# A change to a kernel

A Trainium2 kernel in raw Bass. Each change is traced through the code before it is run; then its result is given, and at the end why.

## The inputs

From the reference program:

~~~python
kernel_name = 'mk_conv_preact_d4_conv_nchw8_r2_9cd7cc'
~~~

The reference program's inputs, by name, type and shape:

~~~text
x: float32 [16, 8, 256, 256]
L1_conv_ln_gamma: float32 [128]
L1_conv_ln_beta: float32 [128]
L1_conv_in_proj_w: float32 [512, 128]
L1_conv_conv_w: float32 [256, 1, 4]
L1_conv_conv_b: float32 [256]
L1_conv_x_proj_w: float32 [72, 256]
L1_conv_dt_proj_w: float32 [256, 8]
L1_conv_dt_proj_b: float32 [256]
L1_conv_A_log: float32 [256, 32]
L1_conv_D: float32 [256]
L1_conv_out_proj_w: float32 [128, 256]
L2_conv_weight: float32 [8, 8, 3, 3]
L2_conv_bias: float32 [8]
L3_conv_weight: float32 [8, 8, 3, 3]
L3_conv_bias: float32 [8]
~~~

## The kernel

This version passes the check below. Parts that the changes do not touch are left out, as marked.

~~~python
from contextlib import ExitStack
import concourse.bass as bass
from concourse import mybir
F32 = mybir.dt.float32
BF16 = mybir.dt.bfloat16
ALU = mybir.AluOpType
ACT = mybir.ActivationFunctionType
P = 128
B, C, H, W = 16, 8, 256, 256
R = 4
TH, TW = H // R, W // R
L = TH * TW
BAND = H // (P // C)
NB = H // BAND
BANDS = BAND // R
T = 512
NC = L // T
TROWS = T // TW
CB = T // W
DI = 256
NH = DI // P
S = 32
DTR = 8
TAPS = 4
PAD = TAPS - 1
XR = 2 * S + DTR
ER = 2 * 3 * C
BORDER = -2.0
EPS = 1e-5
H_RING, HC_RING = 3, 3
AHEAD = 4
C_GROUP, C_RING = 1, 4
A_RING = 3
U_RING = 4
B_RING = 2
POOL_U = [2, 6, 9, 11, 14, 17, 19, 22, 25, 27]
DVE_U = [s for s in range(S) if s not in POOL_U]
ND, NP = len(DVE_U), len(POOL_U)
U_AHEAD = sum(s < U_RING for s in POOL_U)
LAG = 4
GS = 5
LOG_EXP = "natural_log_exp_and_others"
CENTER, VAR, OUT = 0, 3, 5
X_AT, Z_AT = ((6, 6, 7, 7), (9, 9, 10, 10)), ((12,), (14,))
XPROJ, DT_AT = (17, 17), ((21,), (23,))
CENTERED, RSTD, SCALE, LAYER_NORM = 0, 2, 1, 4
COPY_X, COPY_Z, SILU = (6, 9), (11, 13), 13
GATE, STORE_X2, BASE = 2, OUT + 1, 8
SPLIT_HI, SPLIT_REST, SPLIT_MID, SPLIT_LO, STORE_C, MOVE_PARTS = 16, 17, 18, 19, 18, 20
SPLUS_IN, SOFTPLUS, SUM_DT, DT_X, NEXT_G1 = (20, 22), 23, (23, 24), (25, 27), 30
PLACES = ((15, 16, 19, 22), (24, 25, 26, 27), (28, 30, S + 2, S + 2))
CONV_AT = {}
for n, places in enumerate((((1, 0), (1, 1), (1, 2), (2, 0), (2, 1), (2, 2), (3, 0), (3, 1)),
                            ((4, 0), (4, 1), (4, 2), (5, 0), (5, 1), (5, 2), (6, 0), (7, 0)))):
    for k, (c, place) in enumerate(places):
        CONV_AT[n, k] = [c * S + s for s in PLACES[place]]
MEAN_AT = {"joint": (0, 23), "z1": (3, 29), "x1": (6, 24)}
VAR_AT = {"joint": (0, 27), "z1": (4, 0), "x1": (6, 27)}
DIL_SLOTS, STORE_ROWS = (6, 8, 10, 12, 14, 16, 18), 21
PAD_PARTS = 4
PAD_NORM = ("joint", "z1")
PADDED_AT = ((0, 30), (4, 4))
EDGES_AT = ((1, 2), (4, 8))
LOAD_Z = (0, STORE_X2 + 1)
RAW_STATS, Z_STATS, X1_STATS = (0, 6), (0, 14), (6, 17)
X1_LOAD = (6, BASE + 1)
RAW, Z0, Z1, X1 = range(4)
NORMS = {"raw_first": (RAW, RAW + 1), "x1_first": (X1, X1 + 1), "joint": (RAW, Z0 + 1), "z1": (Z1, Z1 + 1),
         "x1": (X1, X1 + 1), "z0_last": (Z0, Z0 + 1), "z1_last": (Z1, Z1 + 1)}
def tensor_extras(c, s):
    at_state = {("center", c): [CENTER], ("var", c): [VAR], ("out", c): [OUT, OUT], ("xproj", c): XPROJ}
    for half in range(NH):
        at_state["x", c, half] = X_AT[half]
        at_state["z", c, half] = Z_AT[half]
        at_state["dt", c, half] = DT_AT[half]
    work = [(part, use) for use, states in at_state.items() for part, at in enumerate(states) if at == s]
    for (n, k), states in CONV_AT.items():
        work += [(part, ("conv", n, k)) for part, at in enumerate(states) if at == c * S + s]
    for name in MEAN_AT:
        if MEAN_AT[name] == (c, s):
            work.append((0, ("gn_mean", name)))
        if VAR_AT[name] == (c, s):
            work.append((0, ("gn_var", name)))
    return work
def n_parts(use):
    return {"x": TAPS, "conv": 4, "conv_last": 4, "out": NH, "out_last": NH, "xproj": NH}.get(use[0], 1)
def bank_of(use):
    return 0 if use[0] in ("center", "var", "x", "z", "xproj", "dt") else 1
FIRST_USES = [("gn_mean", "raw_first"), ("gn_var", "raw_first"), ("gn_mean", "x1_first"), ("gn_var", "x1_first"),
              ("center", -1), ("var", -1), ("x", -1, 0), ("x", -1, 1), ("z", -1, 0), ("z", -1, 1), ("xproj", -1),
              ("dt", -1, 0), ("dt", -1, 1)]
BODY_USES = [use for c in range(NC) for s in range(S) for part, use in tensor_extras(c, s)
             if part == n_parts(use) - 1]
LAST_USES = ([("out_last", 0), ("gn_mean", "z0_last"), ("gn_var", "z0_last")] + [("conv_last", 0, k) for k in range(NC)]
             + [("gn_mean", "z1_last"), ("gn_var", "z1_last")] + [("conv_last", 1, k) for k in range(NC)])
BY_BANK = [[[use for use in uses if bank_of(use) == bank] for uses in (FIRST_USES, BODY_USES, LAST_USES)]
           for bank in range(2)]
def build(nc, x, scan_w, conv_w, const, out):
    x1_dram = nc.dram_tensor("x1_dram", (C, TH, R, R, TW), F32, kind="Internal").ap()
    x2_dram = nc.dram_tensor("x2_dram", (TH, P, TW), F32, kind="Internal").ap()
    bc_dram = nc.dram_tensor("bc_dram", (2, 2 * S, T), F32, kind="Internal").ap()
    with ExitStack() as ctx:
        def sb(name, shape, dt=F32):
            return ctx.enter_context(nc.sbuf_tensor(name, shape, dt))
        def ps(name, shape):
            return ctx.enter_context(nc.psum_tensor(name, shape, F32))
        def sem(name):
            return ctx.enter_context(nc.semaphore(name))
# ... lines 109 to 123 left out
        d_diag = sb("d_diag", [P, NH, P])
        a_neg = sb("a_neg", [P, NH * S])
        gamma = sb("gamma", [P, 1])
        beta = sb("beta", [P, 1])
# ... lines 128 to 132 left out
        vmax = sb("vmax", [P, R, W + 2])
        x1 = sb("x1", [P, L])
        z = sb("z", [P, L])
        padded = sb("padded", [P, NB + 2, W + 2])
# ... lines 137 to 142 left out
        g_log = sb("g_log", [P, 4])
        g_rstd = sb("g_rstd", [P, 4])
        g_shift = sb("g_shift", [P, 4])
        halo = sb("halo", [P, 4])
        spare = sb("spare", [P, 1])
        g1 = sb("g1", [P, T])
        x2 = sb("x2", [P, 2, T])
        u_ln = sb("u_ln", [P, PAD + T])
        cen = sb("cen", [P, T])
        xz = sb("xz", [P, 2, NH, T])
        rstd, sq = xz[:, 0, 0], xz[:, 0, 1]
        xc = sb("xc", [P, NH, T])
        zs = sb("zs", [P, 2, NH, T])
        dt = sb("dt", [P, 2, NH, T])
        dtx = sb("dtx", [P, 2, NH, T])
        parts = sb("parts", [S, 3, T], BF16)
        bc_rows = dt_rows = cen
        b_parts = sb("b_parts", [3 * S, 2, T], BF16)
        u_in = sb("u_in", [P, U_RING, NH, T])
        b_sb = sb("b_sb", [P, B_RING, T])
        h = sb("h", [P, H_RING, NH, T])
        hc = sb("hc", [P, HC_RING, NH, T])
        c_sb = sb("c_sb", [P, C_RING, C_GROUP, T])
        carry = sb("carry", [P, NH, S])
        proj_ps = ps("proj_ps", [P, T])
        side_ps = ps("side_ps", [P, T])
        b_ps = ps("b_ps", [P, T])
        a_ps = ps("a_ps", [P, A_RING, T])
        y_ps = ps("y_ps", [P, NH, T])
        weights_in = sem("weights_in")
        edge_zero = sem("edge_weights_zero")
        select_in = sem("select_in")
        setup_v = sem("setup_v")
        setup_a = sem("setup_a")
        setup_p = sem("setup_p")
        proj_filled = sem("proj_ps_filled")
        proj_emptied = sem("proj_ps_emptied")
        side_filled = sem("side_ps_filled")
        side_emptied = sem("side_ps_emptied")
        raw_in = sem("raw_in")
        dil = sem("dilation_steps")
        x1_rows_out = sem("x1_rows_out")
        x1_in = sem("x1_patch_in")
        st = sem("group_stats")
        gs = sem("group_norm_steps")
        ga = sem("group_rstd")
        g1_done = sem("g1_done")
        base_done = sem("x1_plus_g1")
        x2_out = sem("x2_chunk_out")
        z_in = sem("z_in")
        padded_done = sem("padded_done")
        edge_in = [sem(f"edge_rows_in{k}") for k in range(2)]
        stored = sem("stored")
        carry_u = sem("u_tail_kept")
        rstd_done = sem("rstd_done")
        scaled = sem("token_scaled")
        u_done = sem("u_ln_done")
        silu_done = sem("silu_done")
        hi_done = sem("part_hi")
        rest_done = sem("rest_in_psum")
        mid_done = sem("part_mid")
        parts_in = sem("parts_moved")
        exp_done = sem("dt_exp")
        ln_done = sem("dt_ln")
        dt_done = sem("dt_done")
        dtx_done = sem("dtx_done")
        b_cast = sem("b_broadcast")
        c_stored = sem("c_rows_stored")
        c_in = [sem(f"c_group_in{r}") for r in range(C_RING)]
        u_made = sem("state_input_by_vector")
        pu_made = sem("state_input_by_pool")
        b_in = [sem(f"b_row_in{r}") for r in range(B_RING)]
        a_made = sem("decay")
        h_done = sem("h_done")
        kept = sem("carry_kept")
        hc_done = sem("hc_done")
        summed = sem("y_summed")
        gated = sem("y_gated")
        block = ctx.enter_context(nc.Block())
        def used(b, *use):
            first, body, last = BY_BANK[bank_of(use)]
            if use in first:
                return first.index(use) + 1
            if use in last:
                return len(first) + B * len(body) + last.index(use) + 1
            return b * len(body) + len(first) + body.index(use) + 1
        def read(b, *use):
            return used(b, *use) + 1
        def norm_number(b, name):
            if name in ("raw_first", "x1_first"):
                return ("raw_first", "x1_first").index(name)
            if name in ("z0_last", "z1_last"):
                return 2 + 3 * B + ("z0_last", "z1_last").index(name)
            return b * 3 + 2 + ("joint", "z1", "x1").index(name)
        def chunk(b, c, n=1):
            return (b * NC + (c + 1)) * n
        def state(b, c, s, n=1):
            return (b * (NC * S) + (c * S + s + 1 + AHEAD)) * n
        def start_ahead(engine, *semaphores, n=1):
            for semaphore in semaphores:
                engine.sem_inc(semaphore, AHEAD * n)
        def made_by_vector(b, c, s):
            return (b * NC + c) * ND + DVE_U.index(s) + 1 + AHEAD
        def made_by_pool(b, j):
            return b * (NC * NP) + j + 1 + AHEAD
        def pool_index(c, s):
            return c * NP + POOL_U.index(s)
        def b_loads(b, j):
            return (b * (NC * NP) + j) // B_RING * 16 + 16
        def kept_state(b, c, s):
            return b * ((NC - 1) * S) + (c * S + s + 1)
        def behind(c, s, n):
            at = c * S + s - n
            return at // S, at % S
        def ring_at(n, ring):
            whole = NC * S // ring * ring
            return n % ring if n < whole else n - whole
        def last_user(c, s, ring):
            n = c * S + s
            at = n - 1
            while ring_at(at % (NC * S), ring) != ring_at(n, ring):
                at -= 1
            return at
        def a_slot(s_at, half):
            n = s_at * NH + half
            return n % A_RING if n < UNITS - UNITS % A_RING else n - (UNITS - UNITS % A_RING)
        def a_free(b, c, s, half):
            n = (c * S + s) * NH + half
            slot, at = a_slot(c * S + s, half), n - 1
            while a_slot(at % UNITS // NH, at % NH) != slot:
                at -= 1
            return b * UNITS + at + 1 + AHEAD * NH
        def c_loads(b, c, k):
            return ((b * NC + c) * GROUPS + k) // C_RING * 16 + 16
        N_WEIGHTS = 33
        UNITS, GROUPS = NC * S * NH, S // C_GROUP
        SETUP_V = 4 + NH + TAPS + 2 * (9 + 6)
        SETUP_P = 7
        DIL_AT = [4 + 6 * (k + 1) + 1 + (k == BANDS - 1) for k in range(BANDS)]
        DIL = DIL_AT[-1]
        @block.sync
        def _(sp):
            def load(dst, src):
                sp.dma_start(dst, src).then_inc(weights_in, 16)
# ... lines 287 to 294 left out
            for half in range(NH):
# ... lines 296 to 300 left out
                load(d_skip[:, half:half + 1], scan_w["d"][rows, :])
                load(a_neg[:, half * S:(half + 1) * S], scan_w["a_log"][rows, :])
            load(w_dt[2 * S:, :], scan_w["dt_proj_t"])
            load(gamma[:, :], scan_w["gamma"])
# ... lines 305 to 310 left out
            for n in range(2):
                with nc.allow_non_contiguous_dma(reason="a few weights, once"):
                    load(w_edge[n][0:ER // 2, 0:C * R:R], conv_w[f"above{n}"])
                    load(w_edge[n][ER // 2:ER, P - C * R + R - 1:P:R], conv_w[f"below{n}"])
                load(w_edge[n][ER:ER + 1, :], conv_w[f"bias{n}"])
            sp.dma_start(x1[0:3 * S, :], const["select"]).then_inc(select_in, 16)
            def load_raw(image):
                img = x[bass.ds(image, 1)].rearrange("o c (g r) w -> (o c g) (r w)", r=BAND)
                sp.dma_start(raw[:, 1:BAND + 1, :], img).then_inc(raw_in, 16)
                sp.dma_start(raw[1:P, 0:1, :], img[0:P - 1, (BAND - 1) * W:]).then_inc(raw_in, 16)
                sp.dma_start(raw[0:P - 1, BAND + 1:, :], img[1:P, 0:W]).then_inc(raw_in, 16)
            def store_x1_rows(number, k):
                sp.wait_ge(dil, number * DIL + DIL_AT[k])
                sp.dma_start(x1_dram.rearrange("c (g l) r q w -> l (c g) r (q w)", l=BANDS)[k],
                             vmax[:, :, 0:W]).then_inc(x1_rows_out, 16)
            def load_x1(number):
                sp.wait_ge(x1_rows_out, number * (BANDS * 16) + BANDS * 16)
                for ch in range(C):
                    sp.dma_start(x1[ch * R * R:(ch + 1) * R * R, :].rearrange("p (t w) -> p t w", w=TW),
                                 x1_dram[ch].rearrange("t r q w -> (r q) t w")).then_inc(x1_in, 16)
            def move_parts(b, c):
                sp.wait_ge(proj_emptied, read(b, "xproj", c))
                for k in range(3):
                    if k == 2:
                        sp.wait_ge(c_stored, chunk(b, c + 1, 16))
                    sp.dma_start(b_parts[k * S:(k + 1) * S, (c + 1) % 2, :], parts[:, k, :]).then_inc(parts_in, 16)
            def store_c(b, c):
                sp.wait_ge(hi_done, chunk(b, c + 1))
                sp.dma_start(bc_dram[(c + 1) % 2], bc_rows[0:2 * S, :]).then_inc(c_stored, 16)
            def load_c(b, c, k):
                if k >= C_RING:
                    sp.wait_ge(hc_done, state(b, c, (k - C_RING) * C_GROUP + C_GROUP - 1))
                first = S + k % GROUPS * C_GROUP
                rows = bc_dram[(c + k // GROUPS) % 2, first:first + C_GROUP, :]
                sp.dma_start(c_sb[:, k % C_RING], rows.partition_broadcast(P)).then_inc(c_in[k % C_RING], 16)
            def load_b(b, j):
                if j >= B_RING:
                    sp.wait_ge(pu_made, made_by_pool(b, j - B_RING))
                row = POOL_U[j % NP]
                sp.dma_start(b_sb[:, j % B_RING, :],
                             bc_dram[j // NP % 2, row:row + 1, :].partition_broadcast(P)).then_inc(b_in[j % B_RING], 16)
            def store_x2(b, use):
                c = use[1]
                sp.wait_ge(side_emptied, read(b, *use))
                if c == 1:
                    sp.wait_ge(z_in, b * (BANDS * 16) + BANDS * 16)
                at = (c - 1) % NC
                sp.dma_start(x2_dram[at * TROWS:(at + 1) * TROWS].rearrange("t p w -> p t w"),
                             x2[:, (c + 1) % 2].rearrange("p (t w) -> p t w", w=TW)).then_inc(x2_out, 16)
            def load_z(b):
                sp.wait_ge(x2_out, chunk(b, 0, 16) + 16)
                for k in range(BANDS):
                    sp.dma_start(z[k * C * R:(k + 1) * C * R, :].rearrange("p (g w) -> p g w", g=NB),
                                 z_source(k)).then_inc(z_in, 16)
            def z_source(k):
                return x2_dram.rearrange("t p w -> t (p w)").rearrange("(g l) (m v) -> l m g v", l=BANDS, v=W)[k]
            def load_edge(b, n, k, conv="conv"):
                if k < 2:
                    sp.wait_ge(padded_done, (b * 2 + n) * PAD_PARTS + PAD_PARTS)
                else:
                    sp.wait_ge(side_filled, used(b, conv, n, k - 2))
                for dw in range(3):
                    sp.dma_start(edge[dw * C:(dw + 1) * C, k % 2, :].rearrange("p (g w) -> p g w", w=W),
                                 padded[P - C * R + R - 1:P:R, CB * k:CB * (k + 1), dw:dw + W]).then_inc(edge_in[k % 2], 16)
                    sp.dma_start(edge[(3 + dw) * C:(4 + dw) * C, k % 2, :].rearrange("p (g w) -> p g w", w=W),
                                 padded[0:C * R:R, CB * k + 2:CB * (k + 1) + 2, dw:dw + W]).then_inc(edge_in[k % 2], 16)
            def store_output(b, image, conv="conv"):
                sp.wait_ge(side_emptied, read(b, conv, 1, NC - 1))
                for k in range(BANDS):
                    for r in range(R):
                        rows = raw[k * C * R + r:(k + 1) * C * R:R, 1:BAND + 1, :]
                        sp.dma_start(out_rows(image, k * R + r), rows).then_inc(stored, 16)
            def out_rows(image, r):
                return out[bass.ds(image, 1)].rearrange("o c (g r) w -> r (o c) g w", r=BAND)[r]
# ... lines 385 to 446 left out
        def _(pool):
# ... lines 448 to 455 left out
            def scale_tokens(b, c):
                pool.wait_ge(rstd_done, chunk(b, c + 1))
                pool.tensor_tensor(cen[:, :], cen[:, :], rstd[:, :], ALU.mult).then_inc(scaled, 1)
            def make_base(b, c):
                pool.wait_ge(g1_done, chunk(b, c + 1))
                pool.wait_ge(x2_out, chunk(b, c, 16) + 16)
                at = (c + 1) % NC
                pool.tensor_tensor(x2[:, at % 2], x1[:, at * T:(at + 1) * T], g1[:, :], ALU.add).then_inc(base_done, 1)
            def softplus_sum(b, c, half):
                pool.wait_ge(ln_done, chunk(b, c + 1))
                pool.tensor_tensor(dt[:, (c + 1) % 2, half], xz[:, 0, half], xz[:, 1, half],
                                   ALU.add).then_inc(dt_done, 1)
            def dt_times_x(b, c, half):
                pool.wait_ge(dt_done, chunk(b, c + 1, NH) - (NH - 1 - half))
                pool.wait_ge(silu_done, chunk(b, c + 1))
                at = (c + 1) % 2
                pool.tensor_tensor(dtx[:, at, half], dt[:, at, half], xc[:, half], ALU.mult).then_inc(dtx_done, 1)
            def add_dilated(number, k):
                last = number * DIL + DIL_AT[k]
                pool.wait_ge(dil, last - 1)
                pool.tensor_tensor(vmax[:, :, 0:W].rearrange("p r (q w) -> p r q w", q=R),
                                   norm[:, 1:R + 1, 1:W + 1].rearrange("p r (w q) -> p r q w", q=R),
                                   raw[:, k * R + 1:(k + 1) * R + 1, :].rearrange("p r (w q) -> p r q w", q=R),
                                   ALU.add).then_inc(dil, 1)
            def make_u(b, c, s):
                j = pool_index(c, s)
                if s == POOL_U[0]:
                    pool.wait_ge(dtx_done, chunk(b, c, NH))
                pool.wait_ge(b_in[j % B_RING], b_loads(b, j))
                if c or s >= U_RING:
                    pool.wait_ge(h_done, state(b, *behind(c, s, U_RING), NH))
                pool.tensor_tensor(u_in[:, s % U_RING], dtx[:, c % 2],
                                   b_sb[:, j % B_RING:j % B_RING + 1, :].broadcast_to([P, NH, T]),
                                   ALU.mult).then_inc(pu_made, 1)
            for k in range(BANDS):
                add_dilated(0, k)
            pool.wait_ge(g1_done, 1)
            pool.tensor_tensor(x2[:, 0], x1[:, 0:T], g1[:, :], ALU.add).then_inc(base_done, 1)
            scale_tokens(0, -1)
            for half in range(NH):
                softplus_sum(0, -1, half)
            for half in range(NH):
                dt_times_x(0, -1, half)
            start_ahead(pool, hc_done, pu_made)
            for s in range(U_RING):
                if s in POOL_U:
                    make_u(0, 0, s)
            with pool.Fori(0, B) as b:
                for c in range(NC):
                    for s in range(S):
                        if s % C_GROUP == 0:
                            k = s // C_GROUP
                            pool.wait_ge(c_in[k % C_RING], c_loads(b, c, k))
                        pool.wait_ge(h_done, state(b, c, s, NH))
                        pool.wait_ge(summed, state(b, 0, last_user(c, s, HC_RING)))
                        pool.tensor_tensor(hc[:, ring_at(c * S + s, HC_RING)], h[:, ring_at(c * S + s, H_RING)],
                                           c_sb[:, s // C_GROUP % C_RING, s % C_GROUP:s % C_GROUP + 1, :].broadcast_to([P, NH, T]),
# ... lines 513 to 517 left out
                        for half in range(NH):
                            if s == SUM_DT[half]:
                                softplus_sum(b, c, half)
                            if s == DT_X[half]:
                                dt_times_x(b, c, half)
                        if (s + U_RING) % S in POOL_U:
                            make_u(b, *behind(c, s, -U_RING))
                        if 1 <= c <= BANDS and s == DIL_SLOTS[-1]:
                            add_dilated(b + 1, c - 1)
        @block.scalar
        def _(act):
            act.preload_act_table_set(LOG_EXP)
            act.wait_ge(weights_in, N_WEIGHTS * 16)
            act.activation(a_neg[:, :], a_neg[:, :], ACT.Exp).then_inc(setup_a, 1)
            act.wait_ge(select_in, 16)
            for k, s in enumerate(DVE_U):
                made = act.activation(select[:, k * P:(k + 1) * P], x1[0:3 * S, s * P:(s + 1) * P], ACT.Copy)
            made.then_inc(setup_a, 1)
            act.wait_ge(setup_v, 1)
            def group_rstd(b, name):
                lo, hi = NORMS[name]
                act.wait_ge(side_filled, used(b, "gn_var", name))
                act.activation(g_log[:, lo:hi], side_ps[:, 0:hi - lo], ACT.Ln, bias=eps_col[:, :]).then_inc(side_emptied, 1)
                act.wait_ge(side_emptied, read(b, "gn_var", name))
                act.activation(g_rstd[:, lo:hi], g_log[:, lo:hi], ACT.Exp, scale=-0.5).then_inc(ga, 1)
            def centered(b, c):
                act.wait_ge(proj_filled, used(b, "center", c))
                act.wait_ge(c_stored, chunk(b, c, 16))
                act.activation(cen[:, :], proj_ps[:, :], ACT.Copy)
                act.activation(sq[:, :], proj_ps[:, :], ACT.Square).then_inc(proj_emptied, 1)
            def token_rstd(b, c):
                act.wait_ge(proj_filled, used(b, "var", c))
                act.activation(rstd[:, :], proj_ps[:, :], ACT.Ln, bias=eps_col[:, :]).then_inc(proj_emptied, 1)
                act.wait_ge(proj_emptied, read(b, "var", c))
                act.activation(rstd[:, :], rstd[:, :], ACT.Exp, scale=-0.5).then_inc(rstd_done, 1)
            def layer_norm(b, c):
                if (c + 1) % NC:
                    act.activation(u_ln[:, 0:PAD], u_ln[:, T:T + PAD], ACT.Copy).then_inc(carry_u, 1)
                else:
                    act.memzero(u_ln[:, 0:PAD]).then_inc(carry_u, 1)
                act.wait_ge(carry_u, chunk(b, c + 1))
                act.wait_ge(scaled, chunk(b, c + 1))
                act.activation(u_ln[:, PAD:], cen[:, :], ACT.Identity, bias=beta[:, :],
                               scale=gamma[:, :]).then_inc(u_done, 1)
            def copy_x(b, c, half):
                act.wait_ge(proj_filled, used(b, "x", c, half))
                act.activation(xz[:, 0, half], proj_ps[:, :], ACT.Identity,
                               bias=conv_bias[:, half:half + 1]).then_inc(proj_emptied, 1)
            def copy_z(b, c, half):
                act.wait_ge(proj_filled, used(b, "z", c, half))
                act.activation(xz[:, 1, half], proj_ps[:, :], ACT.Copy).then_inc(proj_emptied, 1)
            def silus(b, c):
                act.wait_ge(proj_emptied, read(b, "z", c, NH - 1))
                act.activation(xc[:, :, :], xz[:, 0], ACT.Silu)
                act.activation(zs[:, (c + 1) % 2], xz[:, 1], ACT.Silu).then_inc(silu_done, 1)
                act.preload_act_table_set(LOG_EXP)
            def split_hi(b, c):
                act.wait_ge(proj_filled, used(b, "xproj", c))
                act.activation(dt_rows[2 * S:XR, :], proj_ps[2 * S:XR, :], ACT.Copy)
                act.activation(bc_rows[0:2 * S, :], proj_ps[0:2 * S, :], ACT.Copy)
                act.activation(parts[:, 0, :], proj_ps[0:S, :], ACT.Copy).then_inc(hi_done, 1)
            def split_mid(b, c):
                act.wait_ge(rest_done, chunk(b, c + 1))
                act.activation(parts[:, 1, :], proj_ps[0:S, :], ACT.Copy).then_inc(mid_done, 1)
            def softplus_in(b, c, half):
                act.wait_ge(proj_filled, used(b, "dt", c, half))
                act.activation(xz[:, 0, half], proj_ps[:, :], ACT.Abs, bias=dt_bias[:, half:half + 1])
                act.activation(xz[:, 1, half], proj_ps[:, :], ACT.Relu,
                               bias=dt_bias[:, half:half + 1]).then_inc(proj_emptied, 1)
            def softplus_log(b, c):
                act.wait_ge(proj_emptied, read(b, "dt", c, NH - 1))
                act.activation(xz[:, 0], xz[:, 0], ACT.Exp, scale=-1.0).then_inc(exp_done, 1)
                act.wait_ge(exp_done, chunk(b, c + 1))
                act.activation(xz[:, 0], xz[:, 0], ACT.Ln, bias=1.0).then_inc(ln_done, 1)
            def make_decay(b, c, s):
                if s == 0:
                    act.wait_ge(dt_done, chunk(b, c, NH))
                for half in range(NH):
                    act.wait_ge(h_done, a_free(b, c, s, half))
                    at = half * S + s
                    act.activation(a_ps[:, a_slot(c * S + s, half)], dt[:, c % 2, half], ACT.Exp,
                                   scale=a_neg[:, at:at + 1]).then_inc(a_made, 1)
            def keep(b, c, s):
                act.wait_ge(h_done, state(b, c, s, NH))
                act.activation(carry[:, :, s:s + 1], h[:, ring_at(c * S + s, H_RING), :, T - 1:T], ACT.Copy).then_inc(kept, 1)
            def normed(kind, dst, src):
                return act.activation(dst, src, ACT.Identity, bias=g_shift[:, kind:kind + 1],
                                      scale=g_rstd[:, kind:kind + 1])
            def shift_ready(b, name):
                act.wait_ge(gs, norm_number(b, name) * GS + GS)
            def normalise_band(number, k):
                act.wait_ge(dil, number * DIL + 4 + 6 * k + (k > 0))
                first, last = (1 if k == 0 else 0), (R + 1 if k == BANDS - 1 else R + 2)
                normed(RAW, norm[:, first:last, 1:W + 1], raw[:, k * R + first:k * R + last, :]).then_inc(dil, 1)
            def make_g1(b, c):
                at = (c + 2) % NC
                act.wait_ge(proj_filled, used(b, "center", c))
                act.wait_ge(base_done, chunk(b, c + 1))
                normed(X1, g1[:, :], x1[:, at * T:(at + 1) * T]).then_inc(g1_done, 1)
            def pad(b, n, part):
                rows = NB // PAD_PARTS
                first = part * rows
                normed(Z0 + n, padded[:, 1 + first:1 + first + rows, 1:W + 1].rearrange("p g (w q) -> p g q w", q=R),
                       z[:, first * W:(first + rows) * W].rearrange("p (g q w) -> p g q w", g=rows, q=R)
                       ).then_inc(padded_done, 1)
            group_rstd(0, "raw_first")
            shift_ready(0, "raw_first")
# ... lines 625 to 627 left out
            shift_ready(0, "x1_first")
            normed(X1, g1[:, :], x1[:, 0:T]).then_inc(g1_done, 1)
            centered(0, -1)
            token_rstd(0, -1)
# ... lines 632 to 642 left out
            make_g1(0, -1)
            start_ahead(act, a_made, n=NH)
            with act.Fori(0, B) as b:
                make_decay(b, 0, 0)
                for c in range(NC):
                    for s in range(S):
                        if s + 1 < S or c + 1 < NC:
                            make_decay(b, *behind(c, s, -1))
                        if (c or s) and (c < NC - 1 or s == 0):
                            keep(b, *behind(c, s, 1))
                        if s == CENTERED:
                            centered(b, c)
# ... lines 655 to 671 left out
                        if s == SOFTPLUS:
                            softplus_log(b, c)
                        for name in VAR_AT:
                            if VAR_AT[name] == (c, s - 1):
                                group_rstd(b, name)
                        for n in range(2):
# ... lines 678 to 680 left out
                            if 0 <= part < PAD_PARTS:
                                pad(b, n, part)
                        if 1 <= c <= BANDS and s == DIL_SLOTS[0]:
                            normalise_band(b + 1, c - 1)
                        if s == NEXT_G1:
                            if c == NC - 2:
                                shift_ready(b, "x1")
                            make_g1(b, c)
            for n, name in enumerate(("z0_last", "z1_last")):
# ... lines 690 to 694 left out
        def _(pe):
# ... lines 696 to 699 left out
            def take_scratch(b, *use):
                pe.wait_ge(proj_emptied if bank_of(use) == 0 else side_emptied, used(b, *use))
            def group_product(b, name, rhs):
                lo, hi = NORMS[name]
                for n in range(lo, hi):
                    mm = pe.matmul(side_ps[:, n - lo:n - lo + 1], (group_z if n in (Z0, Z1) else group_m)[:, :],
                                   rhs(n), start=True, stop=True, skip_group_check=True)
                mm.then_inc(side_filled, 1)
            def group_mean(b, name):
                pe.wait_ge(gs, norm_number(b, name) * GS + 1)
                take_scratch(b, "gn_mean", name)
                group_product(b, name, lambda n: mv[:, n, 0:1])
            def group_var(b, name):
                pe.wait_ge(gs, norm_number(b, name) * GS + 4)
                take_scratch(b, "gn_var", name)
                group_product(b, name, lambda n: g_var[:, n:n + 1])
            def center(b, c):
                pe.wait_ge(g1_done, chunk(b, c + 1))
                take_scratch(b, "center", c)
                pe.matmul(proj_ps[:, :], center_m[:, :], g1[:, :], start=True, stop=True).then_inc(proj_filled, 1)
            def variance(b, c):
                take_scratch(b, "var", c)
                pe.matmul(proj_ps[:, :], mean_m[:, :], sq[:, :], start=True, stop=True).then_inc(proj_filled, 1)
            def project_x(b, c, half, tap):
                if tap == 0:
                    pe.wait_ge(u_done, chunk(b, c + 1))
                    take_scratch(b, "x", c, half)
                mm = pe.matmul(proj_ps[:, :], w_x[:, tap, half * P:(half + 1) * P], u_ln[:, tap:tap + T],
                               start=(tap == 0), stop=(tap == TAPS - 1), skip_group_check=True)
                if tap == TAPS - 1:
                    mm.then_inc(proj_filled, 1)
            def project_z(b, c, half):
                take_scratch(b, "z", c, half)
                pe.matmul(proj_ps[:, :], w_z[:, half * P:(half + 1) * P], u_ln[:, PAD:],
                          start=True, stop=True).then_inc(proj_filled, 1)
            def x_proj(b, c, half):
                if half == 0:
                    pe.wait_ge(silu_done, chunk(b, c + 1))
                    take_scratch(b, "xproj", c)
                mm = pe.matmul(proj_ps[0:XR, :], w_xp[:, half, :], xc[:, half],
                               start=(half == 0), stop=(half == NH - 1), skip_group_check=True)
                if half == NH - 1:
                    mm.then_inc(proj_filled, 1)
            def dt_proj(b, c, half):
                pe.wait_ge(hi_done, chunk(b, c + 1))
                take_scratch(b, "dt", c, half)
                pe.matmul(proj_ps[:, :], w_dt[2 * S:XR, half * P:(half + 1) * P], dt_rows[2 * S:XR, :],
                          start=True, stop=True).then_inc(proj_filled, 1)
            def out_proj(b, use, half):
                c = use[1]
                if half == 0:
                    pe.wait_ge(gated, chunk(b, c))
                    take_scratch(b, *use)
                mm = pe.matmul(side_ps[:, :], w_out[:, half, :], zs[:, (c + 1) % 2, half],
                               start=(half == 0), stop=(half == NH - 1), skip_group_check=True)
                if half == NH - 1:
                    mm.then_inc(side_filled, 1)
            def sum_states(b, c, s):
                pe.wait_ge(hc_done, state(b, c, s))
                if s == 0:
                    pe.wait_ge(gated, chunk(b, c))
                    for half in range(NH):
                        pe.matmul(y_ps[:, half], d_diag[:, half, :], xc[:, half],
                                  start=True, stop=False, skip_group_check=True)
                for half in range(NH):
                    mm = pe.matmul(y_ps[:, half], ident[:, :], hc[:, ring_at((c * S + s) % (NC * S), HC_RING), half],
                                   start=False, stop=(s == S - 1), skip_group_check=True)
                mm.then_inc(summed, 1)
# ... lines 768 to 800 left out
            with pe.Fori(0, B) as b:
                for c in range(NC):
                    pe.wait_ge(parts_in, chunk(b, c, 3 * 16))
                    for s in range(S):
                        if s in DVE_U:
                            k = DVE_U.index(s)
                            pe.wait_ge(u_made, made_by_vector(b, c, s) - 1)
                            pe.matmul(b_ps[:, :], select[:, k * P:(k + 1) * P], b_parts[:, c % 2, :],
                                      start=True, stop=True).then_inc(b_cast, 1)
# ... lines 810 to 818 left out
        def _(dve):
            steps = 0
            def own(ins):
                nonlocal steps
                steps += 1
                ins.then_inc(setup_v, 1)
                dve.wait_ge(setup_v, steps)
            own(dve.memset(eps_col[:, :], EPS))
            dve.wait_ge(weights_in, N_WEIGHTS * 16)
            dve.wait_ge(setup_a, 1)
            own(dve.tensor_scalar(a_neg[:, :], a_neg[:, :], -1.0, None, ALU.mult))
            for k in reversed(range(TAPS)):
                own(dve.tensor_tensor(w_x[:, k, :], w_x[:, 0, :], norm[:, k, 0:DI], ALU.mult))
# ... lines 832 to 835 left out
            for n in range(2):
                for dw in range(3):
                    for kh in range(3):
                        j = 72 * n + C * (3 * kh + dw)
                        w = sq[:, j:j + C].unsqueeze(1).unsqueeze(3)
                        at = sq[:, 144 + 16 * kh:144 + 16 * (kh + 1)].rearrange("p (l r) -> p l r", r=R).unsqueeze(2)
                        dst = cen[:, 0:P] if kh else w_main[n][:, dw, :]
                        own(dve.tensor_tensor(dst.rearrange("p (l c r) -> p l c r", l=BANDS, c=C),
                                              w.broadcast_to([P, BANDS, C, R]), at.broadcast_to([P, BANDS, C, R]),
# ... lines 845 to 847 left out
            def partition_stats(kind, k, src):
                return dve.bn_stats(stats[:, kind, k, :], src)
            def raw_stats(k):
                return partition_stats(RAW, k, raw[:, 1 + 2 * k:3 + 2 * k, :].rearrange("p a w -> p (a w)"))
            def z_stats(kind, k):
                return partition_stats(kind, k, z[:, k * T:(k + 1) * T])
            def x1_stats(k):
                return partition_stats(X1, k, x1[:, k * T:(k + 1) * T])
            def group_local(b, name):
                lo, hi = NORMS[name]
                dve.wait_ge(st, norm_number(b, name) + 1)
                dve.memset(spare[:, :], 0.0)
                for n in range(lo, hi):
                    last = dve.bn_aggr(mv[:, n, :], stats[:, n, :, :])
                last.then_inc(gs, 1)
# ... lines 863 to 873 left out
            def group_shift(b, name):
                lo, hi = NORMS[name]
                dve.wait_ge(ga, norm_number(b, name) + 1)
                dve.scalar_tensor_tensor(out=g_shift[:, lo:hi], in0=g_mean[:, lo:hi], scalar=-1.0,
                                         in1=g_rstd[:, lo:hi], op0=ALU.mult, op1=ALU.mult).then_inc(gs, 1)
                dve.wait_ge(gs, norm_number(b, name) * GS + 5)
            def scale_step(number, at, ins):
                ins.then_inc(dil, 1)
                dve.wait_ge(dil, number * DIL + at)
            def halo_scales(number):
                for side in range(2):
                    keep, fill = halo_keep[:, 2 * side:2 * side + 1], halo_keep[:, 2 * side + 1:2 * side + 2]
                    scale_step(number, 1 + 2 * side,
                               dve.tensor_scalar(halo[:, 2 * side:2 * side + 1], keep, g_rstd[:, RAW:RAW + 1], None,
                                                    ALU.mult))
                    scale_step(number, 2 + 2 * side,
                               dve.scalar_tensor_tensor(out=halo[:, 2 * side + 1:2 * side + 2], in0=keep,
                                                           scalar=g_shift[:, RAW:RAW + 1], in1=fill,
                                                           op0=ALU.mult, op1=ALU.add))
            def dilate(number, k, step):
# ... lines 894 to 897 left out
                if step < 5 + has_halo:
                    dve.wait_ge(dil, number * DIL + at - 1)
                if has_halo and step == 1:
                    side, row = (0, 0) if k == 0 else (1, R + 1)
                    ins = dve.tensor_scalar(norm[:, row:row + 1, inner], raw[:, k * R + row:k * R + row + 1, :],
                                            halo[:, 2 * side:2 * side + 1], halo[:, 2 * side + 1:2 * side + 2],
                                            ALU.mult, ALU.add)
                elif step == 1 + has_halo:
                    if k:
                        dve.wait_ge(x1_rows_out, number * (BANDS * 16) + k * 16)
                    ins = dve.tensor_tensor(vmax[:, :, :], norm[:, 0:R, :], norm[:, 1:R + 1, :], ALU.max)
                elif step == 2 + has_halo:
                    ins = dve.tensor_tensor(vmax[:, :, :], vmax[:, :, :], norm[:, 2:R + 2, :], ALU.max)
                elif step == 3 + has_halo:
                    ins = dve.tensor_tensor(top, vmax[:, :, 0:W], vmax[:, :, 1:W + 1], ALU.max)
                elif step == 4 + has_halo:
                    ins = dve.tensor_tensor(top, top, vmax[:, :, 2:W + 2], ALU.max)
                else:
                    return
                ins.then_inc(dil, 1)
            def add_conv(b, use):
                _, n, k = use
                dve.wait_ge(side_filled, used(b, *use))
                if use == ("conv", 1, 0):
                    dve.wait_ge(dil, (b + 1) * DIL + DIL)
                block_z = z[:, k * T:(k + 1) * T].rearrange("p (g q w) -> p g q w", g=CB, q=R)
                block_o = raw[:, 1 + CB * k:1 + CB * (k + 1), :].rearrange("p g (w q) -> p g q w", q=R)
                dve.tensor_tensor(block_o if n else block_z, side_ps[:, :].rearrange("p (g w q) -> p g q w", g=CB, q=R),
                                  block_z, ALU.add).then_inc(side_emptied, 1)
            def conv_stats(b, use):
                k = use[2]
                dve.wait_ge(side_emptied, read(b, *use))
                last = z_stats(Z1, k)
                if k == NC - 1:
                    last.then_inc(st, 1)
            def make_u(b, c, s):
                if s == DVE_U[0]:
                    dve.wait_ge(dtx_done, chunk(b, c, NH))
                dve.wait_ge(b_cast, made_by_vector(b, c, s))
                if c or s >= U_RING:
                    dve.wait_ge(h_done, state(b, *behind(c, s, U_RING), NH))
                dve.tensor_tensor(u_in[:, s % U_RING], dtx[:, c % 2],
                                  b_ps[:, :].unsqueeze(1).broadcast_to([P, NH, T]), ALU.mult).then_inc(u_made, 1)
            def scan(b, c, s, half):
                r = ring_at(c * S + s, H_RING)
                if half == 0:
                    before = last_user(c, s, H_RING)
                    dve.wait_ge(hc_done, state(b, 0, before))
                    if 0 <= before < (NC - 1) * S:
                        dve.wait_ge(kept, kept_state(b, 0, before))
                    if s in DVE_U:
                        dve.wait_ge(u_made, made_by_vector(b, c, s))
                    else:
                        dve.wait_ge(pu_made, made_by_pool(b, pool_index(c, s)))
                dve.wait_ge(a_made, state(b, c, s, NH) - (NH - 1 - half))
                start = carry[:, half, s:s + 1] if c else 0.0
                dve.tensor_tensor_scan(h[:, r, half], a_ps[:, a_slot(c * S + s, half)], u_in[:, s % U_RING, half], start,
                                       ALU.mult, ALU.add).then_inc(h_done, 1)
            def split_rest(b, c):
                dve.wait_ge(hi_done, chunk(b, c + 1))
                dve.tensor_tensor(proj_ps[0:S, :], proj_ps[0:S, :], parts[:, 0, :], ALU.subtract).then_inc(rest_done, 1)
            def split_lo(b, c):
                dve.wait_ge(mid_done, chunk(b, c + 1))
                dve.tensor_tensor(parts[:, 2, :], proj_ps[0:S, :], parts[:, 1, :], ALU.subtract).then_inc(proj_emptied, 1)
            def gate(b, c):
                dve.wait_ge(summed, state(b, *behind(c, 0, 1)))
                dve.tensor_tensor(zs[:, (c + 1) % 2], y_ps[:, :, :], zs[:, (c + 1) % 2],
                                  ALU.mult).then_inc(gated, 1)
            def residual(b, use):
                c = use[1]
                dve.wait_ge(side_filled, used(b, *use))
                dve.tensor_tensor(x2[:, (c + 1) % 2], x2[:, (c + 1) % 2], side_ps[:, :],
                                  ALU.add).then_inc(side_emptied, 1)
            dve.wait_ge(raw_in, 3 * 16)
            for k in range(NC):
                last = raw_stats(k)
            last.then_inc(st, 1)
            dve.sem_inc(proj_emptied, 1)
            dve.sem_inc(side_emptied, 1)
            group_local(0, "raw_first")
            group_deviation(0, "raw_first")
            group_shift(0, "raw_first")
            halo_scales(0)
            for k in range(BANDS):
                for step in range(1, len(DIL_SLOTS)):
                    dilate(0, k, step)
            dve.wait_ge(x1_in, C * 16)
            for k in range(NC):
                last = x1_stats(k)
            last.then_inc(st, 1)
            group_local(0, "x1_first")
            group_deviation(0, "x1_first")
            group_shift(0, "x1_first")
            split_rest(0, -1)
            split_lo(0, -1)
            start_ahead(dve, u_made)
            start_ahead(dve, h_done, n=NH)
            with dve.Fori(0, B) as b:
                if 0 in DVE_U:
                    make_u(b, 0, 0)
                for c in range(NC):
                    for s in range(S):
                        scan(b, c, s, 0)
                        if s == GATE:
                            gate(b, c)
                        if (s + 1 < S or c + 1 < NC) and (s + 1) % S in DVE_U:
                            make_u(b, *behind(c, s, -1))
                        scan(b, c, s, 1)
                        if s == OUT:
                            residual(b, ("out", c))
                        if s == SPLIT_REST:
                            split_rest(b, c)
                        if s == SPLIT_LO:
                            split_lo(b, c)
                        if c == RAW_STATS[0] and 0 <= s - RAW_STATS[1] < NC:
                            if s == RAW_STATS[1]:
                                dve.wait_ge(raw_in, (b + 2) * 3 * 16)
                            raw_stats(s - RAW_STATS[1])
                        if c == Z_STATS[0] and 0 <= s - Z_STATS[1] < NC:
                            if s == Z_STATS[1]:
                                dve.wait_ge(z_in, (b + 1) * BANDS * 16)
                            last = z_stats(Z0, s - Z_STATS[1])
                            if s - Z_STATS[1] == NC - 1:
                                last.then_inc(st, 1)
                                group_local(b, "joint")
                        if c == X1_STATS[0] and 0 <= s - X1_STATS[1] < NC // 2:
                            if s == X1_STATS[1]:
                                dve.wait_ge(x1_in, (b + 2) * C * 16)
                            for k in range(2):
                                last = x1_stats(2 * (s - X1_STATS[1]) + k)
                            if s - X1_STATS[1] == NC // 2 - 1:
                                last.then_inc(st, 1)
                                group_local(b, "x1")
                        for name in MEAN_AT:
                            if MEAN_AT[name] == (c, s - 1):
                                group_deviation(b, name)
                            if VAR_AT[name] == (c, s - 2):
                                group_shift(b, name)
                                if name == "joint":
                                    halo_scales(b + 1)
                        if 1 <= c <= BANDS and s in DIL_SLOTS[1:]:
                            dilate(b + 1, c - 1, DIL_SLOTS.index(s))
                        for (n, k), states in CONV_AT.items():
                            if states[-1] == c * S + s:
                                add_conv(b, ("conv", n, k))
                            if n == 0 and states[-1] + 1 == c * S + s:
                                conv_stats(b, ("conv", n, k))
                                if k == NC - 1:
                                    group_local(b, "z1")
            gate(B, 0)
            residual(B, ("out_last", 0))
# ... lines 1049 to 1060 left out
def tables():
# ... lines 1062 to 1065 left out
    select = np.tile(np.kron(np.eye(S), np.ones((1, P))), (3, 1))
# ... lines 1067 to 1076 left out
def kernel(x, L1_conv_ln_gamma, L1_conv_ln_beta, L1_conv_in_proj_w, L1_conv_conv_w, L1_conv_conv_b,
# ... lines 1078 to 1082 left out
    def column(a):
        return np.asarray(a).reshape(-1, 1)
# ... lines 1085 to 1094 left out
    for n, (w, bias) in enumerate(((L2_conv_weight, L2_conv_bias), (L3_conv_weight, L3_conv_bias))):
        w = np.asarray(w)
        by_tap = w.transpose(1, 2, 3, 0).reshape(C, 9 * C)
        convs[f"main{n}"] = np.tile(np.repeat(by_tap, R, axis=0), (BANDS, 1))
        convs[f"above{n}"] = w[:, :, 0, :].transpose(2, 1, 0).reshape(3 * C, C)
        convs[f"below{n}"] = w[:, :, 2, :].transpose(2, 1, 0).reshape(3 * C, C)
        convs[f"bias{n}"] = np.tile(np.repeat(np.asarray(bias), R), BANDS).reshape(1, P)
    nc = bacc.Bacc("TRN2", target_bir_lowering=False, num_devices=1)
    arrays = {}
    def give(name, a):
        a = np.ascontiguousarray(a)
        arrays[name] = a
        return nc.dram_tensor(name, a.shape, mybir.dt.from_np(a.dtype), kind="ExternalInput").ap()
# ... lines 1108 to 1111 left out
    out = nc.dram_tensor("out", (B, C, H, W), F32, kind="ExternalOutput").ap()
# ... lines 1113 to 1115 left out
~~~

## The check

Each version is built for the chip and then run in the instruction-level simulator with its race detector on. The run must end, and the outputs must be finite and agree with the reference within bounds. A version can fail by a data race, a semaphore race, a deadlock, NaN or inf, wrong values, a read of memory that it has not written, or a refusal by the build. The simulator fills memory that was never written with NaN and refuses most reads of bytes that still belong to an earlier tile.

## Change 1, to the kernel above

~~~diff
--- before.py
+++ after.py
@@ -164,6 +164,7 @@
         hc = sb("hc", [P, HC_RING, NH, T])
         c_sb = sb("c_sb", [P, C_RING, C_GROUP, T])
         carry = sb("carry", [P, NH, S])
+        first_a = sb("first_a", [P, NH, S])
         proj_ps = ps("proj_ps", [P, T])
         side_ps = ps("side_ps", [P, T])
         b_ps = ps("b_ps", [P, T])
@@ -215,6 +216,8 @@
         a_made = sem("decay")
         h_done = sem("h_done")
         kept = sem("carry_kept")
+        first_done = sem("first_decays")
+        carried = sem("carry_in_first_input")
         hc_done = sem("hc_done")
         summed = sem("y_summed")
         gated = sem("y_gated")
@@ -251,6 +254,10 @@
             return (b * (NC * NP) + j) // B_RING * 16 + 16
         def kept_state(b, c, s):
             return b * ((NC - 1) * S) + (c * S + s + 1)
+        def carried_state(b, c, s):
+            return b * ((NC - 1) * S) + (c - 1) * S + s + 1
+        def first_chunk(b, c):
+            return b * (NC - 1) + c
         def behind(c, s, n):
             at = c * S + s - n
             return at // S, at % S
@@ -592,11 +599,30 @@
             def make_decay(b, c, s):
                 if s == 0:
                     act.wait_ge(dt_done, chunk(b, c, NH))
+                    if c:
+                        for half in range(NH):
+                            first = act.activation(first_a[:, half, :], a_neg[:, half * S:(half + 1) * S], ACT.Exp,
+                                                   scale=dt[:, c % 2, half, 0:1])
+                        first.then_inc(first_done, 1)
                 for half in range(NH):
                     act.wait_ge(h_done, a_free(b, c, s, half))
                     at = half * S + s
                     act.activation(a_ps[:, a_slot(c * S + s, half)], dt[:, c % 2, half], ACT.Exp,
                                    scale=a_neg[:, at:at + 1]).then_inc(a_made, 1)
+                    if c and half == 0:
+                        add_carry(b, c, s)
+            def add_carry(b, c, s):
+                if s == 0:
+                    act.wait_ge(first_done, first_chunk(b, c))
+                if s in DVE_U:
+                    act.wait_ge(u_made, made_by_vector(b, c, s))
+                else:
+                    act.wait_ge(pu_made, made_by_pool(b, pool_index(c, s)))
+                for half in range(NH):
+                    u0 = u_in[:, s % U_RING, half, 0:1]
+                    made = act.activation(u0, first_a[:, half, s:s + 1], ACT.Identity, bias=u0,
+                                          scale=carry[:, half, s:s + 1])
+                made.then_inc(carried, 1)
             def keep(b, c, s):
                 act.wait_ge(h_done, state(b, c, s, NH))
                 act.activation(carry[:, :, s:s + 1], h[:, ring_at(c * S + s, H_RING), :, T - 1:T], ACT.Copy).then_inc(kept, 1)
@@ -945,13 +971,14 @@
                     dve.wait_ge(hc_done, state(b, 0, before))
                     if 0 <= before < (NC - 1) * S:
                         dve.wait_ge(kept, kept_state(b, 0, before))
-                    if s in DVE_U:
+                    if c:
+                        dve.wait_ge(carried, carried_state(b, c, s))
+                    elif s in DVE_U:
                         dve.wait_ge(u_made, made_by_vector(b, c, s))
                     else:
                         dve.wait_ge(pu_made, made_by_pool(b, pool_index(c, s)))
                 dve.wait_ge(a_made, state(b, c, s, NH) - (NH - 1 - half))
-                start = carry[:, half, s:s + 1] if c else 0.0
-                dve.tensor_tensor_scan(h[:, r, half], a_ps[:, a_slot(c * S + s, half)], u_in[:, s % U_RING, half], start,
+                dve.tensor_tensor_scan(h[:, r, half], a_ps[:, a_slot(c * S + s, half)], u_in[:, s % U_RING, half], 0.0,
                                        ALU.mult, ALU.add).then_inc(h_done, 1)
             def split_rest(b, c):
                 dve.wait_ge(hi_done, chunk(b, c + 1))
@@ -993,15 +1020,16 @@
             start_ahead(dve, u_made)
             start_ahead(dve, h_done, n=NH)
             with dve.Fori(0, B) as b:
-                if 0 in DVE_U:
-                    make_u(b, 0, 0)
+                for s in range(2):
+                    if s in DVE_U:
+                        make_u(b, 0, s)
                 for c in range(NC):
                     for s in range(S):
                         scan(b, c, s, 0)
                         if s == GATE:
                             gate(b, c)
-                        if (s + 1 < S or c + 1 < NC) and (s + 1) % S in DVE_U:
-                            make_u(b, *behind(c, s, -1))
+                        if (s + 2 < S or c + 1 < NC) and (s + 2) % S in DVE_U:
+                            make_u(b, *behind(c, s, -2))
                         scan(b, c, s, 1)
                         if s == OUT:
                             residual(b, ("out", c))
~~~

### Trace

1. Inventory of the hunks.
- New SBUF tile `first_a [P, NH, S]` fp32, 256 bytes per partition.
- New semaphores `first_done` and `carried`.
- New counters `carried_state` and `first_chunk`.
- ACT: `make_decay` at s = 0 with c > 0 computes `first_a`. After half 0 it calls `add_carry`, which rewrites column 0 of `u_in[s % 4]`.
- DVE `scan`: for c > 0 it waits `carried` in place of `u_made`/`pu_made`, and the initial value becomes 0.0.
- DVE loop: `make_u` runs two states ahead instead of one, still between `scan(b, c, s, 0)` and `scan(b, c, s, 1)`. The prologue makes states 0 and 1.

2. Counters. `carried_state(b, c, s) = b*7*32 + (c-1)*32 + s + 1` with NC = 8. At b=0, c=1, s=0 it is 1; at c=7, s=31 it is 224; at b=1, c=1, s=0 it is 225. There is one increment per state with c > 0, so these agree. `first_chunk(0,1)` = 1 and `first_chunk(1,1)` = 8 after seven increments. These agree as well.

3. Arithmetic. h[0] = a[0]*carry + u[0]. `first_a[:, half, s]` = exp(a_neg * dt[0]), with scale as a [P,1] operand, which the ScalarE page allows. `add_carry` gives Identity(first_a*carry + u0), and a scan from 0.0 then has that as its first element. The value is the same up to rounding.

4. Does ACT read `carry` and `first_a` soundly? `first_done` is waited at s = 0, so `first_a` is complete. `carry[:, :, 0]` for c=1 is written by `keep(0, 0)` at ACT state (0,1) and read at ACT state (0,31). DVE waits `kept` before reusing the h slot, and ACT's later `wait_ge(h_done, a_free(...))` follows that scan, so an ordering chain exists. `keep(c, s)` overwrites carry only after `h_done(c, s)`, which needs `carried`. This is ordered.

5. Slots of `u_in`. `make_u` for s+2 writes slot (s+2)%4 and waits `h_done` of state s-2, both halves, which DVE issued one state earlier. The scan in flight uses slot s%4. There is no overlap. The removed `u_made` wait for c > 0 is carried by ACT's `u_made`/`pu_made` waits ahead of `carried`.

6. ACT against DVE. At ACT state s, `add_carry(s+1)` waits `u_made(s+1)`, now issued by DVE in state s-1 between the two scans. Before it, half 0 of decay s+1 is unit 2s+2, and with ring 3 it waits for unit 2s-1, the second scan of s-1. The `u_made` event is earlier than that scan, so no cycle arises between these two.

7. PE against DVE: what does `make_u(s+2)` need? It waits `b_cast >= made_by_vector(b, c, s+2)`. PE increments `b_cast` for state t at the head of its own iteration t: `if s in DVE_U: ... pe.matmul(b_ps...)`. Hence PE must have left all of iteration s+1, extras included, before DVE passes the middle of state s. Formerly `make_u(s+1)` needed only iteration s finished. Does any extra of iteration s+1 wait for something DVE does at the end of state s?

8. Early states. `gate` at DVE s=2 precedes `make_u(4)`. The sum of the previous chunk's last state belongs to PE iteration 3 if LAG = 4 is applied as its name says (that call is not visible). `b_cast(3)` needs `u_made(1)`, already given, so this does not block. OUT: PE iteration 5 needs `gated`, given in DVE state 2. Passing.

9. Projection bank. DVE's `split_lo` ends state 19; PE's first "dt" use is in iteration 21. `make_u(21)` in DVE state 19 needs `b_cast(21)`, at the head of iteration 21, before that extra. It holds, with no slack left.

10. Norm "joint". `z_stats` runs over s = 14..21 and `group_local` closes DVE state 21. PE's mean is in iteration 23, behind `b_cast(23)`. This holds. For "x1", stats end at (6,20) and the mean is at 24. This is fine.

11. Norm "z1". `CONV_AT[0, 7]` has place (3, 1), so its states are 3*32 + 24, 25, 26, 27. `conv_stats` fires when `states[-1] + 1 == c * S + s`, that is (3,28), and with k == NC - 1 it calls `group_local(b, "z1")`, the only source of that `gs` step. These lines close the body of DVE state 28. `MEAN_AT["z1"] = (3, 29)`, so `tensor_extras(3, 29)` carries `("gn_mean", "z1")`, and `group_mean` opens with `pe.wait_ge(gs, norm_number(b, name) * GS + 1)`. For b=0 that is 3*5+1 = 16.

12. Now DVE state (3,28): `scan(28, 0)`, then `make_u(b, 3, 30)`, since 30 is not in `POOL_U`. It waits `b_cast` for 30. PE issues that matmul at the head of iteration 30, after iteration 29's extras. Iteration 29 waits `gs >= 16`, given only after DVE passes `make_u`. PE waits for DVE and DVE waits for PE: a closed cycle. In the old order DVE state 28 waited only `b_cast(29)`, ahead of the extra in iteration 29.

13. Does the same shape occur earlier? `CONV_AT[0, 1]` ends at (1,27), and `add_conv` is at the end of DVE state 27. `CONV_AT[0, 2]` starts in PE iteration (1,28) on the same `side_ps`, and it must not overwrite before `side_emptied`. `make_u(29)` in DVE state 27 needs `b_cast(29)`, after iteration 28. If `convolve` calls `take_scratch` at its first part (its body is left out), the hang comes already in chunk 1. The body that places the extras in PE's loop is partly left out too, but it follows the printed `b_cast` block inside the same `for s`, and `BODY_USES` fixes extras by state.

14. Could other engines break the cycle? The `gs` increment that `group_mean` awaits for "z1" comes from DVE's `group_local`, and `b_cast` has PE as its only source. Neither ACT, Pool nor SP can help.

15. Weighing. Sums, slots and carry values hold. The cycle in step 12 exists on every schedule because both sides are in-order streams, with step 13 probably meeting it sooner. No output is compared before the stall. The forecast is a run that stops in a deadlock between PE and DVE during the first image.

Verdict before the run: it deadlocks (chance of passing: 4 in 100).

### Result

The version deadlocked.

~~~text
DeadlockException: Deadlock detected!
simulate(): machine quiescent with 10 timeline(s) still parked — deadlock:
  Core 0: PE waits for ACT, ACT waits for DVE, DVE waits for PE.
  The program has branches, so an instruction said to be still to come may never run.
  Core 0: PE is stuck at I-13361 (Matmult, kernel.py:800): side_ps_emptied (Sem109) is 10 and must be >= 11. ACT I-7913 (Activation, kernel.py:547) adds 1 on each pass of its loop, and ACT is stuck in that loop at I-8600; 50 more instructions would add to it.
  Core 0: ACT is stuck at I-8600 (Activation, kernel.py:610): h_done (Sem149) is 127 and must be >= 128. DVE I-15806 (TensorScalarPtr, kernel.py:981) adds 1 on each pass of its loop, and DVE is stuck in that loop at I-17051; 511 more instructions would add to it.
  Core 0: DVE is stuck at I-17051 (EventSemaphore, just before kernel.py:965): b_broadcast (Sem138) is 45 and must be >= 46. PE I-12710 (Matmult, kernel.py:834) adds 1 on each pass of its loop, and PE is stuck in that loop at I-13361; 175 more instructions would add to it.
  Core 0: SP is stuck at I-562 (DMACopy, kernel.py:352): hc_done (Sem153) is 63 and must be >= 64. PL I-2127 (TensorTensor, kernel.py:518) adds 1 on each pass of its loop, and PL is stuck in that loop at I-3343; 255 more instructions would add to it.
  Core 0: PL is stuck at I-3343 (EventSemaphore, just before kernel.py:518): h_done (Sem149) is 127 and must be >= 128. DVE I-158
~~~

## Trying a fix

Step 13 found it: PE's `side_ps_emptied` 10, needing 11, is `("conv", 0, 2)` awaiting DVE's `add_conv` at (1,27); DVE's `b_broadcast` 45, needing 46, is `make_u` for (1,29). Placing `make_u` after every DVE extra mends this and step 12.

~~~diff
--- before.py
+++ after.py
@@ -1029,6 +1029,4 @@
                         if s == GATE:
                             gate(b, c)
-                        if (s + 2 < S or c + 1 < NC) and (s + 2) % S in DVE_U:
-                            make_u(b, *behind(c, s, -2))
                         scan(b, c, s, 1)
                         if s == OUT:
@@ -1073,4 +1071,6 @@
                                 if k == NC - 1:
                                     group_local(b, "z1")
+                        if (s + 2 < S or c + 1 < NC) and (s + 2) % S in DVE_U:
+                            make_u(b, *behind(c, s, -2))
             gate(B, 0)
             residual(B, ("out_last", 0))
~~~

`add_conv` and `group_local` of state s now precede the wait that needs PE out of iteration s+1, so both cycles open. Inputs stay two states ahead, before `add_carry` needs them. Counts and slots do not change. The risk is a left-out PE extra that needs ACT or DVE work of its own iteration, or a race in `add_carry` that the stall hid; the printed places show neither, so a pass is likelier. Chance of passing: 77 in 100.

The patched version failed with a data race.

~~~text
RaceCondition: Single-core race (core 0)
WRITE(first_a) without proper synchronization with prior op READ(first_a) which is Activation instruction #360, but this WRITE is only synchronized with Activation instructions through #356.
Prior Instruction I-8642 : ACT Activation wait:S[state_input_by_vector]>=R[Activation_tmp_8639] out=[dt.float32@u_in_set+3072:[[4096, 128], [1, 1]]] in=[dt.float32@first_a_set+31:[[64, 128], [1, 1]], dt.float32@u_in_set+3072:[[4096, 128], [1, 1]], dt.float32@carry_set+31:[[64, 128], [1, 1]], 0] func=ActivationFunctionType.Identity 
Current Instruction I-8660 : ACT Activation wait:S[dt_done]>=R[Activation_tmp_8657] out=[dt.float32@first_a_set:[[64, 128], [1, 32]]] in=[dt.float32@a_neg_set:[[64, 128], [1, 32]], 0, dt.float32@dt_set:[[2048, 128], [1, 1]], 0] func=ActivationFunctionType.Exp 
~~~

### A second try, on top of the first

The run gets past the point where PE and DVE stood still, so the first fault is gone and a race that it hid now shows. In ACT's `add_carry` for (1,31), I-8642 (#360) reads column 31 of `first_a`. Soon after, `make_decay` for (2,0) rewrites `first_a` in I-8660. Its only wait on the way is `dt_done`, and ACT is synchronized only through #356. Queue order alone does not pass the check. The change set this off by keeping one `first_a` tile without a wait before its rewrite. A repair that keeps one `first_a` tile must wait until the last `add_carry` of the chunk before is complete. `carried` counts exactly that: `carried_state(b, c - 1, S - 1)` is `b * 224 + (c - 1) * 32`, 32 at (2,0). At c = 1 it is `b * 224`, all earlier images' increments.

~~~diff
--- before.py
+++ after.py
@@ -601,4 +601,5 @@
                     act.wait_ge(dt_done, chunk(b, c, NH))
                     if c:
+                        act.wait_ge(carried, carried_state(b, c - 1, S - 1))
                         for half in range(NH):
                             first = act.activation(first_a[:, half, :], a_neg[:, half * S:(half + 1) * S], ACT.Exp,
~~~

The wait covers every reader of the old `first_a`, and all counted increments come from earlier ACT instructions that need nothing later, so no cycle arises. `keep` against `carry` is ordered through `h_done`. The early inputs of an image reuse slots whose scans are covered by `a_made` and `hc_done` waits. The remaining risk is another same-engine hazard, or a left-out extra in a later chunk that stalls. Chance of passing: 80 in 100.

The patched version passed the check.

Run 2 confirms that the moved `make_u` and the wait on `carried` pass together; the patched version was not run on a chip. The patch cures both faults. It gives up `make_u` between the two scans; a second `first_a` by chunk parity is another possible mend. Forecast 1's "show neither" is false: the printed `make_decay` shows the rewrite. "Its only wait on the way" overlooks the waits in `a_free`, `keep` and `make_g1`; none of them covers the `add_carry` of (1,31). For the second fault only the race detector speaks: both instructions are on ACT, and no run shows a wrong value from it.

## Why change 1 failed

`make_u` two ahead needs all PE extras of iteration s+1, and those may not need what DVE does later in state s. The rule comes from PE's loop, which issues the broadcast for a state at the head of that iteration. Before the change, `make_u` in DVE state s needed only iteration s finished, and what DVE owed those extras was done by the end of state s-1. The waits are real semaphore waits, so a chip would hang too.

The second fault has its own rule: a tile that is kept for a chunk may be rewritten only once its last readers are known to be complete, and between two ACT instructions the check does not take queue order for that. Before the change there was no `first_a`; DVE's scan took its start straight from `carry`, which `keep` rewrites after a wait on `h_done`.

The trace in hindsight. Step 13 names the cycle that was met, and step 7 gives its rule. The message settles step 13's doubt about the left-out `convolve`, since PE is stuck on `side_ps_emptied` before the broadcast. Step 12's `gs` cycle follows from the printed lines but lies later, in chunk 3, and no run reached it in the failing version. The patched version no longer has it, because `group_local` for "z1" now comes before `make_u` in the same state.

Step 5 is false in "which DVE issued one state earlier": in state s the wait is for state s-2, two states earlier. Step 4 checked that `first_a` is complete before it is read, but not that its rewrite at the next chunk comes after the last `add_carry` has read it. The first try's run failed there, and the patched version adds the wait. Step 8 rested on a guess about `LAG`; step 13 on left-out lines, as it said.

To carry over. When one in-order engine's wait is moved a state ahead, list every extra that its partner runs before giving that signal, and check that none needs work the first engine does after the new wait. Here each bank handover and each `gs` step with a gap of one state had to be checked. For a new tile that is rewritten each chunk, check the wait before the rewrite as well as the one before the read.
